# A change to a kernel

A Trainium2 kernel in Tile for eight cores. Each change is traced through the code before it is run; then its result is given, and at the end why.

## The inputs

From the reference program:

~~~python
kernel_name = 'mk_decoder_postln_d1_seqx_r8_10f5de'
~~~

The reference program's inputs, by name, type and shape, before any split over the cores:

~~~text
x: bfloat16 [16, 128, 128]
ctx_1024: bfloat16 [16, 77, 128]
L0_attn_W1: bfloat16 [128, 128]
L0_attn_W2: bfloat16 [128, 128]
L0_attn_W3: bfloat16 [128, 128]
L0_attn_Wo: bfloat16 [128, 128]
L0_xattn_Wq: bfloat16 [128, 128]
L0_ffn_gate_w: bfloat16 [128, 8]
L0_ffn_w1s: bfloat16 [8, 128, 512]
L0_ffn_w2s: bfloat16 [8, 512, 128]
L0_ffn_w3s: bfloat16 [8, 128, 512]
~~~

## The kernel

This version passes the check below. Lines that stand in the diff are not repeated here, as marked.

~~~python
import math
import numpy as np
import ml_dtypes
import concourse.bass as bass
import concourse.tile as tile
from concourse import mybir
from concourse.replica_groups import get_cc_xor_peer_info
BF = mybir.dt.bfloat16
F32 = mybir.dt.float32
HF = mybir.dt.float16
U32 = mybir.dt.uint32
ACTF = mybir.ActivationFunctionType
# ... lines 13 to 39 stand in the diff
    cos, sin = np.cos(fr), np.sin(fr)
    order = np.array([8 * r + c for c in range(8) for r in range(16)])
    cosT, sinT = cos[order].T, sin[order].T
# ... lines 43 to 357 stand in the diff
                k = (rank * ndma) % len(bits)
# ... lines 359 to 366 stand in the diff
~~~

## The check

Each version is built for the chip and then run in the instruction-level simulator with its race detector on. The run must end, and the outputs must be finite and agree with the reference within bounds. A version can fail by a data race, a semaphore race, a deadlock, NaN or inf, wrong values, a read of memory that it has not written, or a refusal by the build. The simulator fills memory that was never written with NaN and refuses most reads of bytes that still belong to an earlier tile. Tile gives a tile its slot at its first write; tiles of one tag take their slots in the order in which the code first writes them, while other ready work may be reordered; a deadlock over slots is found when the kernel is built.

## Change 1, to the kernel above

~~~diff
--- before.py
+++ after.py
@@ -13,27 +13,33 @@
 ALU = mybir.AluOpType
 AX = mybir.AxisListType
 POOL = mybir.EngineType.Pool
+PE = mybir.EngineType.PE
+ACT = mybir.EngineType.Activation
+DVE = mybir.EngineType.DVE
 NB = 2
 S = 128
 D = 128
 LK = 77
 NE = 8
 EPS = 1e-5
-C_ID, C_R, C_TQ, C_TK, C_MK = 0, 128, 384, 512, 640
-C_N = 640 + LK + 1
+C_PM, C_MK, C_BM, C_I16, C_IO = 0, 128, 206, 214, 230
+C_N = 238
 def input_shard_spec():
     cores = ("core_a", "core_b", "hbm")
     return {"x": (cores, None, None), "ctx_1024": (cores, None, None)}
 def _consts():
     t = np.zeros((128, C_N), np.float32)
-    t[:, C_ID:C_ID + 128] = np.eye(128)
     for c in range(8):
-        for d in range(16):
-            t[16 * c + d, C_R + 32 * c + d] = 1.0
-            if d % 2 == 0:
-                t[16 * c + d + 1, C_R + 32 * c + 16 + d] = -1.0
-            else:
-                t[16 * c + d - 1, C_R + 32 * c + 16 + d] = 1.0
+        for r in range(16):
+            t[8 * r + c, C_PM + 16 * c + r] = 1.0
+        t[16 * c:16 * c + 16, C_BM + c] = 1.0
+    for p in range(128):
+        t[p, C_I16 + p % 16] = 1.0
+    t[:, C_IO:C_IO + 8] = np.arange(8)
+    q = np.arange(128)[:, None]
+    k = np.arange(LK)[None, :]
+    t[:, C_MK:C_MK + LK] = np.where(k <= q, 0.0, -1e30)
+    rope = np.zeros((128, 256), np.float32)
     inv = 1.0 / 10000.0 ** (np.arange(0, 16, 2, dtype=np.float32) / 16)
     pos = np.arange(128, dtype=np.float32)
     fr = np.repeat(pos[:, None] * inv[None, :], 2, axis=-1)
@@ -43,315 +49,33 @@
     for g in range(2):
         for blk in range(4):
             rows = slice(64 * g + 16 * blk, 64 * g + 16 * blk + 16)
-            t[rows, C_TQ:C_TQ + 128] = cosT if blk < 2 else sinT
-            t[rows, C_TK:C_TK + 128] = cosT if blk % 2 == 0 else sinT
-    q = np.arange(128)[:, None]
-    k = np.arange(LK)[None, :]
-    t[:, C_MK:C_MK + LK] = np.where(k <= q, 0.0, -1e30)
-    return t
+            rope[rows, 0:128] = cosT if blk < 2 else sinT
+            rope[rows, 128:256] = cosT if blk % 2 == 0 else sinT
+    return t, rope
 def kernel(tc: tile.TileContext, ins: dict, outs: list) -> None:
     nc = tc.nc
     out = outs[0]
-    tab = _consts()
+    tab, rope = _consts()
     cdram = nc.inline_tensor(tab.astype(ml_dtypes.bfloat16), name="ktab")
-    rdram = nc.inline_tensor(tab[:, C_TQ:C_TQ + 256].astype(np.float16), name="krope")
-    bmask = np.zeros((128, 8), np.float32)
-    for c in range(8):
-        bmask[16 * c:16 * c + 16, c] = 1.0
-    i16 = np.zeros((128, 16), np.float32)
-    for p in range(128):
-        i16[p, p % 16] = 1.0
-    small = nc.inline_tensor(
-        np.concatenate([bmask, i16, np.tile(np.arange(8), (128, 1))], 1).astype(ml_dtypes.bfloat16), name="ksmall")
+    rdram = nc.inline_tensor(rope.astype(np.float16), name="krope")
+    recv = nc.dram_tensor("recv", [NB, 8, 128, D], BF)
     import contextlib
     with contextlib.ExitStack() as st:
         sb = st.enter_context(tc.sbuf_pool(name="sb", bufs=1))
         wk = st.enter_context(tc.sbuf_pool(name="wk", bufs=3))
         pp = st.enter_context(tc.tile_pool(name="ps", bufs=1, space=bass.MemoryType.PSUM))
-        def ps(name, shape, bank, dt=F32):
-            return pp.tile(shape, dt, name=name, offset=bank * 2048)
-        nc.scalar.preload_act_table_set("natural_log_exp_and_others")
-        xs = sb.tile([128, NB, D], BF, name="xs")
-        ct = sb.tile([128, C_N], BF, name="ct")
-        rt = sb.tile([128, 256], HF, name="rt")
-        sm = sb.tile([128, 32], BF, name="sm")
-        w1 = sb.tile([128, 128], BF, name="w1")
-        w2 = sb.tile([128, 128], BF, name="w2")
-        w3 = sb.tile([128, 128], BF, name="w3")
-        wo = sb.tile([128, 128], BF, name="wo")
-        wq = sb.tile([128, 128], BF, name="wq")
-        cx = sb.tile([LK, NB, D], BF, name="cx")
-        gw = sb.tile([128, NE], BF, name="gw")
-        fw1 = sb.tile([128, NE, 512], BF, name="fw1")
-        fw3 = sb.tile([128, NE, 512], BF, name="fw3")
-        fw2 = sb.tile([128, NE, 4, 128], BF, name="fw2")
-        nc.sync.dma_start(out=xs[:], in_=ins["x"].rearrange("b s e -> s b e"))
-        nc.scalar.dma_start(out=ct[:], in_=cdram[:])
-        nc.sync.dma_start(out=w1[:], in_=ins["L0_attn_W1"][:, :])
-        nc.gpsimd.dma_start(out=w2[:], in_=ins["L0_attn_W2"][:, :])
-        nc.scalar.dma_start(out=w3[:], in_=ins["L0_attn_W3"][:, :])
-        nc.scalar.dma_start(out=rt[:], in_=rdram[:])
-        nc.sync.dma_start(out=sm[:], in_=small[:])
-        nc.sync.dma_start(out=wo[:], in_=ins["L0_attn_Wo"][:, :])
-        nc.gpsimd.dma_start(out=wq[:], in_=ins["L0_xattn_Wq"][:, :])
-        nc.sync.dma_start(out=cx[:], in_=ins["ctx_1024"].rearrange("b s e -> s b e"))
-        nc.gpsimd.dma_start(out=gw[:], in_=ins["L0_ffn_gate_w"][:, :])
-        w1r = ins["L0_ffn_w1s"].rearrange("e h i -> h e i")
-        w3r = ins["L0_ffn_w3s"].rearrange("e h i -> h e i")
-        w2r = ins["L0_ffn_w2s"].rearrange("e (p j) h -> p e j h", j=4)
-        for lo in (0, 4):
-            nc.sync.dma_start(out=fw1[:, lo:lo + 4], in_=w1r[:, lo:lo + 4])
-            nc.sync.dma_start(out=fw3[:, lo:lo + 4], in_=w3r[:, lo:lo + 4])
-            nc.sync.dma_start(out=fw2[:, lo:lo + 4], in_=w2r[:, lo:lo + 4])
-        recv = sb.tile([128, 8, NB, D], BF, name="recv")
-        mine = sb.tile([128, NB, D], BF, name="mine")
-        nc.gpsimd.memset(recv[:], 0.0)
-        cc_cm = tc.collective(replica_groups=[list(range(8))], shared_outs=[recv[:]], sems=NB)
-        cc = st.enter_context(cc_cm)
-        ident = ct[:, C_ID:C_ID + 128]
-        nm = [sb.tile([128, 2, 64], BF, name=f"nm{b}") for b in range(NB)]
-        vaug = [sb.tile([128, 8, 32], HF, name=f"vaug{b}") for b in range(NB)]
-        vx = sb.tile([LK, NB, D], HF, name="vx")
+        cc = st.enter_context(tc.collective(replica_groups=[list(range(8))], shared_outs=[recv[:]], sems=NB))
+        with tc.manual_schedule(engines={PE, ACT, DVE, POOL}):
+            mine = _compute(tc, nc, ins, out, sb, wk, pp, cdram, rdram)
         for b in range(NB):
-            nc.gpsimd.memset(nm[b][:], 0.0)
-            nc.gpsimd.memset(vaug[b][:], 1.0)
-        idf = sb.tile([128, 128], F32, name="idf")
-        gwf = sb.tile([128, NE], F32, name="gwf")
-        io8 = sb.tile([128, NE], F32, name="io8")
-        mm = nc.tensor.matmul
-        xT_p = ps("xT_p", [128, NB, 128], 6)
-        for b in range(NB):
-            mm(xT_p[:, b], lhsT=xs[:, b], rhs=ident, start=True, stop=True)
-        xT = sb.tile([128, NB, 128], BF, name="xT")
-        nc.vector.tensor_copy(xT[:], xT_p[:])
-        wcq_p = ps("wcq_p", [128, 8, 2, 2, 16], 7)
-        wck_p = ps("wck_p", [128, 8, 2, 32], 0)
-        R = ct[:, C_R:C_R + 256].rearrange("p (c t d) -> p c t d", c=8, t=2)
-        for t in range(2):
-            mm(wcq_p[:, :, t], lhsT=w1[:], rhs=R[:, :, t].unsqueeze(2).to_broadcast([128, 8, 2, 16]),
-               start=True, stop=True)
-        mm(wck_p[:], lhsT=w2[:], rhs=R.rearrange("p c t d -> p c (t d)").unsqueeze(2).to_broadcast([128, 8, 2, 32]),
-           start=True, stop=True)
-        wc = sb.tile([128, 2, 8, 64], BF, name="wc")
-        nc.scalar.copy(wc[:, 0].rearrange("p c m -> p (c m)"), wcq_p[:].rearrange("p c t u d -> p (c t u d)"))
-        nc.vector.tensor_copy(wc[:, 1].rearrange("p c m -> p (c m)"), wck_p[:].rearrange("p c u m -> p (c u m)"))
-        qs, ks, ST = [], [], []
-        tq = rt[:, 0:128].unsqueeze(1).to_broadcast([128, 4, 128])
-        tk = rt[:, 128:256].unsqueeze(1).to_broadcast([128, 4, 128])
-        for b in range(NB):
-            qk = ps(f"qk{b}", [128, 2, 4, 8, 16], 2 + 2 * b)
-            for w in range(2):
-                for c in range(8):
-                    lt = wc[:, w, c]
-                    for g in range(2):
-                        mm(qk[64 * g:64 * g + 64, w, :, c, :], lhsT=lt, rhs=xT[:, b, 64 * g:64 * g + 64],
-                           start=(c == 0), stop=(c == 7), skip_group_check=True)
-            q = sb.tile([128, 4, 128], HF, name=f"q{b}")
-            k = sb.tile([128, 4, 128], HF, name=f"k{b}")
-            nc.vector.tensor_tensor(q[:].rearrange("p i (r c) -> p i c r", c=8), qk[:, 0],
-                                    tq.rearrange("p i (c r) -> p i c r", c=8), ALU.mult)
-            nc.vector.tensor_tensor(k[:], qk[:, 1].rearrange("p i c r -> p i (c r)"), tk, ALU.mult)
-            qs.append(q)
-            ks.append(k)
-        nmT, E = [], []
-        for b in range(NB):
-            s_p = ps(f"s{b}", [128, 2, 4, 128], 0 if b == 0 else 2)
-            for i in range(4):
-                for g in range(2):
-                    sl = slice(64 * g, 64 * g + 64)
-                    mm(s_p[:, g, i], lhsT=qs[b][sl, i], rhs=ks[b][sl, i], start=True, stop=True)
-            nc.vector.tensor_reduce(nm[b][:, :, 0:4], s_p[:], axis=AX.X, op=ALU.max, negate=True)
-        prep = ps("prep", [128, 4, 128], 6)
-        mm(prep[:, 0], lhsT=w3[:], rhs=ident, start=True, stop=True)
-        mm(prep[:, 1], lhsT=wo[:], rhs=ident, start=True, stop=True)
-        mm(prep[:, 2], lhsT=wq[:], rhs=ident, start=True, stop=True)
-        mm(prep[:, 3], lhsT=wq[:], rhs=wq[:], start=True, stop=True)
-        wT = sb.tile([128, 3, 128], BF, name="wT")
-        G = sb.tile([128, 128], HF, name="G")
-        nc.scalar.copy(wT[:], prep[:, 0:3])
-        nc.scalar.mul(G[:], prep[:, 3], 1.0 / math.sqrt(D))
-        vt_p = ps("vt_p", [128, 256], 7)
-        mm(vt_p[:], lhsT=wT[:, 0], rhs=xT[:].rearrange("p b s -> p (b s)"), start=True, stop=True)
-        vt = sb.tile([128, NB, 8, 16], HF, name="vt")
-        nc.scalar.copy(vt[:].rearrange("p b h r -> p (b h r)"), vt_p[:])
-        vexp = [sb.tile([128, 8, 8, 16], HF, name=f"vexp{b}") for b in range(NB)]
-        for b in range(NB):
-            nc.gpsimd.tensor_tensor(
-                vexp[b][:], vt[:, b].unsqueeze(2).to_broadcast([128, 8, 8, 16]),
-                sm[:, 0:8].unsqueeze(1).unsqueeze(3).to_broadcast([128, 8, 8, 16]), ALU.mult)
-        for b in range(NB):
-            v_p = ps(f"v_p{b}", [128, 8, 16], 7)
-            for h in range(8):
-                mm(v_p[:, h], lhsT=vexp[b][:, h].rearrange("p c r -> p (c r)"), rhs=sm[:, 8:24], start=True, stop=True)
-            nc.scalar.copy(vaug[b][:, :, 0:16], v_p[:])
-        ctx_p = ps("ctx_p", [128, NB, LK], 6)
-        for b in range(NB):
-            mm(ctx_p[:, b], lhsT=cx[:, b], rhs=ct[0:LK, C_ID:C_ID + LK], start=True, stop=True)
-        ctxT = sb.tile([128, NB, LK], BF, name="ctxT")
-        nc.scalar.copy(ctxT[:], ctx_p[:])
-        gc_p = ps("gc_p", [128, NB, LK], 6)
-        mm(gc_p[:], lhsT=G[:], rhs=ctxT[:], start=True, stop=True)
-        GC = sb.tile([128, NB, LK], HF, name="GC")
-        nc.scalar.copy(GC[:], gc_p[:])
-        vx_p = ps("vx_p", [LK, NB, D], 6)
-        for b in range(NB):
-            mm(vx_p[:, b], lhsT=ctxT[:, b], rhs=wT[:, 2], start=True, stop=True)
-        nc.scalar.copy(vx[:], vx_p[:])
-        nc.gpsimd.tensor_copy(idf[:], ident)
-        nc.gpsimd.tensor_copy(gwf[:], gw[:])
-        nc.gpsimd.tensor_copy(io8[:], sm[:, 24:32])
-        for b in range(NB):
-            t_p = ps(f"t{b}", [128, 2, 4, 128], 4 if b == 0 else 0)
-            for i in range(4):
-                for g in range(2):
-                    sl = slice(64 * g, 64 * g + 64)
-                    mm(t_p[:, g, i], lhsT=ks[b][sl, i], rhs=qs[b][sl, i], start=(i == 0), stop=False, skip_group_check=True)
-            nt_p = ps(f"nt_p{b}", [128, 128], 6 + b)
-            mm(nt_p[:], lhsT=nm[b][:].rearrange("p g i -> p (g i)"), rhs=ident, start=True, stop=True)
-            nt = sb.tile([128, 128], BF, name=f"nt{b}")
-            nc.scalar.copy(nt[:], nt_p[:])
-            for i in range(4):
-                for g in range(2):
-                    sl = slice(64 * g, 64 * g + 64)
-                    sel = ct[sl, C_ID + 64 * g + i:C_ID + 64 * g + i + 1].to_broadcast([64, 128])
-                    mm(t_p[:, g, i], lhsT=sel, rhs=nt[sl, :], start=False, stop=True, skip_group_check=True)
-            e = sb.tile([128, 2, 4, 128], HF, name=f"e{b}")
-            nc.scalar.activation(e[:], t_p[:], ACTF.Exp, scale=1.0 / math.sqrt(8.0))
-            E.append(e)
-        def ln_stats(b, src, nm_):
-            s6 = wk.tile([128, 6], F32, name=f"s6{nm_}{b}")
-            mv = wk.tile([128, 2], F32, name=f"mv{nm_}{b}")
-            lg = wk.tile([128, 1], F32, name=f"lg{nm_}{b}")
-            rs = wk.tile([128, 1], F32, name=f"rs{nm_}{b}")
-            nc.vector.bn_stats(s6[:], src)
-            nc.vector.bn_aggr(mv[:], s6[:])
-            nc.scalar.activation(lg[:], mv[:, 1:2], ACTF.Ln, bias=epst[:, 0:1])
-            nc.scalar.activation(rs[:], lg[:], ACTF.Exp, scale=-0.5)
-            return mv, rs
-        epst = sb.tile([128, 1], F32, name="epst")
-        nc.vector.memset(epst[:], EPS)
-        x1f, x1b = [], []
-        for b in range(NB):
-            o_p = ps(f"o_p{b}", [128, 8, 32], 6 + b)
-            for h in range(8):
-                mm(o_p[:, h, 0:17], lhsT=E[b][:, h // 4, h % 4], rhs=vaug[b][:, h, 0:17], start=True, stop=True)
-            ri = wk.tile([128, 8], F32, name=f"ri{b}")
-            nc.vector.reciprocal(ri[:], o_p[:, :, 16])
-            o2 = wk.tile([128, 8, 16], HF, name=f"o2{b}")
-            nc.vector.tensor_tensor(o2[:], o_p[:, :, 0:16], ri[:].unsqueeze(2).to_broadcast([128, 8, 16]), ALU.mult)
-            r_p = ps(f"r_p{b}", [128, 128], 6 + b)
-            mm(r_p[:], lhsT=ident, rhs=xs[:, b], start=True, stop=False)
-            mm(r_p[:], lhsT=wT[:, 1], rhs=o2[:].rearrange("p h d -> p (h d)"), start=False, stop=True)
-            mv, rs = ln_stats(b, r_p[:], "a")
-            xb_ = wk.tile([128, 128], HF, name=f"x1b{b}")
-            nc.vector.tensor_scalar(xb_[:], r_p[:], mv[:, 0:1], rs[:, 0:1], ALU.subtract, ALU.mult)
-            x1b.append(xb_)
-            x1f.append(xb_)
-        x2f = sb.tile([128, NB, D], F32, name="x2f")
-        x2T = sb.tile([128, NB, 128], HF, name="x2T")
-        x2Tf = sb.tile([128, NB, 128], F32, name="x2Tf")
-        for b in range(NB):
-            xt_p = ps(f"x1T_p{b}", [128, 128], 6 + b)
-            mm(xt_p[:], lhsT=x1b[b][:], rhs=ident, start=True, stop=True)
-            x1T = wk.tile([128, 128], HF, name=f"x1T{b}")
-            nc.scalar.copy(x1T[:], xt_p[:])
-            sc_p = ps(f"sc_p{b}", [128, LK], 6 + b)
-            mm(sc_p[:], lhsT=ident, rhs=ct[:, C_MK:C_MK + LK], start=True, stop=False)
-            mm(sc_p[:], lhsT=x1T[:], rhs=GC[:, b], start=False, stop=True)
-            nx = wk.tile([128, 1], F32, name=f"nx{b}")
-            nc.vector.tensor_reduce(nx[:], sc_p[:], axis=AX.X, op=ALU.max, negate=True)
-            pr = wk.tile([128, LK], HF, name=f"pr{b}")
-            sumx = wk.tile([128, 1], F32, name=f"sumx{b}")
-            nc.scalar.activation(pr[:], sc_p[:], ACTF.Exp, bias=nx[:, 0:1], accum_out=sumx[:, 0:1])
-            rx = wk.tile([128, 1], F32, name=f"rx{b}")
-            nc.vector.reciprocal(rx[:], sumx[:])
-            pt_p = ps(f"pt_p{b}", [LK, 128], 6 + b)
-            mm(pt_p[:], lhsT=pr[:], rhs=ident, start=True, stop=True)
-            pT = wk.tile([LK, 128], HF, name=f"pT{b}")
-            nc.scalar.copy(pT[:], pt_p[:])
-            pv_p = ps(f"pv_p{b}", [128, 128], 6 + b)
-            mm(pv_p[:], lhsT=pT[:], rhs=vx[:, b], start=True, stop=True)
-            t2 = wk.tile([128, 128], F32, name=f"t2{b}")
-            nc.vector.scalar_tensor_tensor(t2[:], pv_p[:], rx[:, 0:1], x1f[b][:], ALU.mult, ALU.add)
-            mv, rs = ln_stats(b, t2[:], "b")
-            nc.vector.tensor_scalar(x2f[:, b], t2[:], mv[:, 0:1], rs[:, 0:1], ALU.subtract, ALU.mult)
-            x2t_p = ps(f"x2t_p{b}", [128, 128], 6 + b)
-            nc.tensor.transpose(x2t_p[:], x2f[:, b], idf[:])
-            nc.vector.tensor_copy(x2T[:, b], x2t_p[:])
-            nc.scalar.copy(x2Tf[:, b], x2t_p[:])
-        nc.scalar.preload_act_table_set("silu_and_others")
-        comb = []
-        for b in range(NB):
-            lg_p = ps(f"lg_p{b}", [128, NE], 6 + b)
-            mm(lg_p[:], lhsT=x2Tf[:, b], rhs=gwf[:], start=True, stop=True)
-            lg = wk.tile([128, NE], F32, name=f"lgt{b}")
-            m8 = wk.tile([128, 8], F32, name=f"m8{b}")
-            i8 = wk.tile([128, 8], U32, name=f"i8{b}")
-            i8f = wk.tile([128, 8], F32, name=f"i8f{b}")
-            dd = wk.tile([128, 1], F32, name=f"dd{b}")
-            p1 = wk.tile([128, 2], F32, name=f"p1{b}")
-            ca = wk.tile([128, NE], F32, name=f"ca{b}")
-            cb = wk.tile([128, NE], F32, name=f"cb{b}")
-            cm = wk.tile([128, NE], F32, name=f"cm{b}")
-            nc.vector.tensor_copy(lg[:], lg_p[:])
-            nc.vector.max(m8[:], lg[:])
-            nc.vector.max_index(i8[:], m8[:], lg[:])
-            nc.vector.tensor_copy(i8f[:], i8[:])
-            nc.vector.tensor_tensor(dd[:], m8[:, 0:1], m8[:, 1:2], ALU.subtract)
-            th = wk.tile([128, 1], F32, name=f"th{b}")
-            nc.scalar.activation(th[:], dd[:], ACTF.Tanh, scale=0.5)
-            nc.vector.tensor_scalar(p1[:, 0:1], th[:], 0.5, 0.5, ALU.mult, ALU.add)
-            nc.vector.tensor_scalar(p1[:, 1:2], th[:], -0.5, 0.5, ALU.mult, ALU.add)
-            nc.vector.tensor_scalar(ca[:], io8[:], i8f[:, 0:1], p1[:, 0:1], ALU.is_equal, ALU.mult)
-            nc.vector.tensor_scalar(cb[:], io8[:], i8f[:, 1:2], p1[:, 1:2], ALU.is_equal, ALU.mult)
-            nc.vector.tensor_tensor(cm[:], ca[:], cb[:], ALU.add)
-            comb.append(cm)
-        acc = [x2f[:, b] for b in range(NB)]
-        x2Tm = x2T[:].rearrange("p b s -> p (b s)")
-        pend = []
-        def second(e, hf, it, y_p):
-            for b in range(NB):
-                for j in range(2):
-                    mm(y_p[:, b], lhsT=it[:, j, 128 * b:128 * b + 128], rhs=fw2[:, e, 2 * hf + j],
-                       start=(hf == 0 and b == 0 and j == 0), stop=(hf == 1 and j == 1), skip_group_check=True)
-            if hf == 1:
-                for b in range(NB):
-                    a = wk.tile([128, 128], F32, name=f"acc{b}")
-                    nc.vector.scalar_tensor_tensor(a[:], y_p[:, b], comb[b][:, e:e + 1], acc[b], ALU.mult, ALU.add)
-                    acc[b] = a[:]
-        n = 0
-        y_p = None
-        for e in range(NE):
-            y_p = ps(f"y{e}", [128, NB, 128], 4 + e % 2)
-            for hf in range(2):
-                h1 = ps(f"h1_{e}_{hf}", [128, 2, 256], n % 2)
-                h3 = ps(f"h3_{e}_{hf}", [128, 2, 256], 2 + n % 2)
-                n += 1
-                for j in range(2):
-                    mm(h1[:, j], lhsT=fw1[:, e, 2 * hf + j::4], rhs=x2Tm, start=True, stop=True)
-                for j in range(2):
-                    mm(h3[:, j], lhsT=fw3[:, e, 2 * hf + j::4], rhs=x2Tm, start=True, stop=True)
-                sl = wk.tile([128, 2, 256], BF, name="sl")
-                it = wk.tile([128, 2, 256], BF, name="it")
-                nc.scalar.activation(sl[:], h1[:], ACTF.Silu)
-                nc.vector.tensor_tensor(it[:], h3[:], sl[:], ALU.mult)
-                pend.append((e, hf, it, y_p))
-                if len(pend) > 1:
-                    second(*pend.pop(0))
-        while pend:
-            second(*pend.pop(0))
-        nc.scalar.preload_act_table_set("natural_log_exp_and_others")
-        for b in range(NB):
-            mv, rs = ln_stats(b, acc[b], "c")
-            nc.vector.tensor_scalar(mine[:, b], acc[b], mv[:, 0:1], rs[:, 0:1], ALU.subtract, ALU.mult)
-            nc.sync.dma_start(out=out[b], in_=mine[:, b])
+            nc.scalar.dma_start(out=out[b], in_=mine[:, b])
         ndma = 4
         for arm in tc.SwitchCoreId(engines=[POOL], n=128):
             rank = arm.logical % 8
             if rank == 0:
                 cc.wait_entry_barrier(synchronizes=[recv[:]])
                 for b in range(NB):
-                    cc.wait_inc(cc.sems[b], 7 * ndma, acquire=[recv[:, :, b]])
+                    cc.wait_inc(cc.sems[b], 7 * ndma, acquire=[recv[b]])
             else:
                 peer = get_cc_xor_peer_info(arm.logical, rank)
                 bits = [i for i in range(16) if peer.peer_dma_mask >> i & 1]
@@ -359,8 +83,383 @@
                 use = (bits + bits)[k:k + ndma]
                 mask = sum(1 << i for i in use)
                 for b in range(NB):
-                    cc.remote_dma(recv[:, rank, b], mine[:, b], remote_sem=cc.sems[b],
+                    cc.remote_dma(recv[b, rank], mine[:, b], remote_sem=cc.sems[b],
                                   pid=peer.peer_pid, routing_id=peer.peer_routing_id, dma_engine_mask=mask)
-        orr = out.rearrange("(r b) s h -> b s r h", b=NB)
+        orr = out.rearrange("(r b) (q s) h -> b r q (s h)", b=NB, q=16)
         for b in range(NB):
-            nc.sync.dma_start(out=orr[b][:, 1:8], in_=recv[:, 1:8, b])
+            nc.sync.dma_start(out=orr[b][1:8], in_=recv[b, 1:8].rearrange("r (q s) h -> r q (s h)", q=16))
+def _compute(tc, nc, ins, out, sb, wk, pp, cdram, rdram):
+    mm = nc.tensor.matmul
+    V, A, G_ = nc.vector, nc.scalar, nc.gpsimd
+    def ps(name, shape, bank, dt=F32):
+        return pp.tile(shape, dt, name=name, offset=bank * 2048)
+    def T(name, shape, dt):
+        return sb.tile(shape, dt, name=name)
+    xs = T("xs", [128, NB, D], BF)
+    ct = T("ct", [128, C_N], BF)
+    rt = T("rt", [128, 256], HF)
+    w1, w2, w3, wo, wq = (T(n, [128, 128], BF) for n in ("w1", "w2", "w3", "wo", "wq"))
+    cx = T("cx", [LK, NB, D], BF)
+    gw = T("gw", [128, NE], BF)
+    fw1 = T("fw1", [128, NE, 512], BF)
+    fw3 = T("fw3", [128, NE, 512], BF)
+    fw2 = T("fw2", [128, NE, 4, 128], BF)
+    ident = T("ident", [128, 128], BF)
+    R = T("R", [128, 8, 2, 16], BF)
+    nm = [T(f"nm{b}", [128, 2, 64], BF) for b in range(NB)]
+    vaug = [T(f"vaug{b}", [128, 8, 32], HF) for b in range(NB)]
+    epst = T("epst", [128, 1], F32)
+    half = T("half", [128, 1], F32)
+    nc.sync.dma_start(out=w1[:], in_=ins["L0_attn_W1"][:, :])
+    A.dma_start(out=w2[:], in_=ins["L0_attn_W2"][:, :])
+    nc.sync.dma_start(out=xs[:], in_=ins["x"].rearrange("b s e -> s b e"))
+    A.preload_act_table_set("natural_log_exp_and_others")
+    A.dma_start(out=w3[:], in_=ins["L0_attn_W3"][:, :])
+    nc.sync.dma_start(out=rt[:], in_=rdram[:])
+    A.dma_start(out=ct[:], in_=cdram[:])
+    nc.sync.dma_start(out=cx[:], in_=ins["ctx_1024"].rearrange("b s e -> s b e"))
+    w1r = ins["L0_ffn_w1s"].rearrange("e h i -> h e i")
+    w3r = ins["L0_ffn_w3s"].rearrange("e h i -> h e i")
+    w2r = ins["L0_ffn_w2s"].rearrange("e (p j) h -> p e j h", j=4)
+    G_.memset(ident[:], 0.0)
+    G_.affine_select(out=ident[:], in_=ident[:], compare_op=ALU.not_equal, fill=1.0, base=0,
+                     pattern=[[-1, 128]], channel_multiplier=1)
+    G_.dma_start(out=wq[:], in_=ins["L0_xattn_Wq"][:, :])
+    G_.dma_start(out=wo[:], in_=ins["L0_attn_Wo"][:, :])
+    G_.dma_start(out=gw[:], in_=ins["L0_ffn_gate_w"][:, :])
+    for lo in (0, 4):
+        nc.sync.dma_start(out=fw1[:, lo:lo + 4], in_=w1r[:, lo:lo + 4])
+        nc.sync.dma_start(out=fw3[:, lo:lo + 4], in_=w3r[:, lo:lo + 4])
+        nc.sync.dma_start(out=fw2[:, lo:lo + 4], in_=w2r[:, lo:lo + 4])
+    V.memset(epst[:], EPS)
+    V.memset(half[:], -0.5)
+    for b in range(NB):
+        V.memset(nm[b][:], 0.0)
+        V.memset(vaug[b][:], 1.0)
+    idv = ident[:].rearrange("p (c d two) -> p c d two", c=8, two=2)
+    R1 = R[:, :, 1].rearrange("p c (d two) -> p c d two", two=2)
+    V.tensor_copy(R[:, :, 0], ident[:].rearrange("p (c d) -> p c d", c=8))
+    V.tensor_scalar(R1[:, :, :, 0], idv[:, :, :, 1], -1.0, None, ALU.mult)
+    V.tensor_copy(R1[:, :, :, 1], idv[:, :, :, 0])
+    wcq_p = ps("wcq_p", [128, 8, 2, 2, 16], 7)
+    wck_p = ps("wck_p", [128, 8, 2, 32], 0)
+    for t in range(2):
+        mm(wcq_p[:, :, t], lhsT=w1[:], rhs=R[:, :, t].unsqueeze(2).to_broadcast([128, 8, 2, 16]),
+           start=True, stop=True)
+    mm(wck_p[:], lhsT=w2[:], rhs=R[:].rearrange("p c t d -> p c (t d)").unsqueeze(2).to_broadcast([128, 8, 2, 32]),
+       start=True, stop=True)
+    xT_p = ps("xT_p", [128, 4, 128], 6)
+    for b in range(NB):
+        mm(xT_p[:, b], lhsT=xs[:, b], rhs=ident[:], start=True, stop=True)
+    mm(xT_p[:, 2], lhsT=w3[:], rhs=ident[:], start=True, stop=True)
+    wc = T("wc", [128, 2, 8, 64], BF)
+    xT = T("xT", [128, NB, 128], BF)
+    w3T = T("w3T", [128, 128], BF)
+    A.copy(wc[:, 0].rearrange("p c m -> p (c m)"), wcq_p[:].rearrange("p c t u d -> p (c t u d)"))
+    V.tensor_copy(wc[:, 1].rearrange("p c m -> p (c m)"), wck_p[:].rearrange("p c u m -> p (c u m)"))
+    A.copy(xT[:], xT_p[:, 0:2])
+    A.copy(w3T[:], xT_p[:, 2])
+    qk = [ps(f"qk{b}", [128, 2, 4, 8, 16], 2 + 2 * b) for b in range(NB)]
+    def proj(b, w):
+        for c in range(8):
+            for g in range(2):
+                mm(qk[b][64 * g:64 * g + 64, w, :, c, :], lhsT=wc[:, w, c], rhs=xT[:, b, 64 * g:64 * g + 64],
+                   start=(c == 0), stop=(c == 7), skip_group_check=True)
+    for w in range(2):
+        proj(0, w)
+    vt_p = ps("vt_p", [128, 512], 7)
+    mm(vt_p[:, 0:256], lhsT=w3T[:], rhs=xT[:].rearrange("p b s -> p (b s)"), start=True, stop=True)
+    for w in range(2):
+        proj(1, w)
+    wst = T("wst", [128, 6], F32)
+    wmv = T("wmv", [128, 2], F32)
+    wqc = T("wqc", [128, 128], HF)
+    V.bn_stats(wst[:], wq[:])
+    V.bn_aggr(wmv[:], wst[:])
+    V.tensor_scalar(wqc[:], wq[:], wmv[:, 0:1], None, ALU.subtract)
+    prep = ps("prep", [128, 3, 128], 6)
+    mm(prep[:, 0], lhsT=wo[:], rhs=ident[:], start=True, stop=True)
+    mm(prep[:, 1], lhsT=wq[:], rhs=ident[:], start=True, stop=True)
+    mm(prep[:, 2], lhsT=wq[:], rhs=wqc[:], start=True, stop=True)
+    ctx_p = vt_p[:, 256:256 + NB * LK].rearrange("p (b k) -> p b k", b=NB)
+    for b in range(NB):
+        mm(ctx_p[:, b], lhsT=cx[:, b], rhs=ident[0:LK, 0:LK], start=True, stop=True)
+    tq = rt[:, 0:128].unsqueeze(1).to_broadcast([128, 4, 128])
+    tk = rt[:, 128:256].unsqueeze(1).to_broadcast([128, 4, 128])
+    qs = [T(f"q{b}", [128, 4, 128], HF) for b in range(NB)]
+    ks = [T(f"k{b}", [128, 4, 128], HF) for b in range(NB)]
+    raw = [[T(f"raw{b}{w}", [128, 4, 128], HF) for w in range(2)] for b in range(NB)]
+    flat = lambda b, w: qk[b][:, w].rearrange("p i c r -> p i (c r)")
+    vt = T("vt", [128, NB, 8, 16], HF)
+    V.tensor_tensor(qs[0][:], flat(0, 0), tq, ALU.mult)
+    A.copy(raw[0][1][:], flat(0, 1))
+    V.tensor_tensor(ks[0][:], raw[0][1][:], tk, ALU.mult)
+    A.copy(vt[:].rearrange("p b h r -> p (b h r)"), vt_p[:, 0:256])
+    for w in range(2):
+        A.copy(raw[1][w][:], flat(1, w))
+    vexp = [T(f"vexp{b}", [128, 8, 8, 16], HF) for b in range(NB)]
+    for b in range(NB):
+        G_.tensor_tensor(
+            vexp[b][:], vt[:, b].unsqueeze(2).to_broadcast([128, 8, 8, 16]),
+            ct[:, C_BM:C_BM + 8].unsqueeze(1).unsqueeze(3).to_broadcast([128, 8, 8, 16]), ALU.mult)
+    s_p = [ps(f"s{b}", [128, 2, 4, 128], 2 * b) for b in range(NB)]
+    def scores(b):
+        for i in range(4):
+            for g in range(2):
+                sl = slice(64 * g, 64 * g + 64)
+                mm(s_p[b][:, g, i], lhsT=qs[b][sl, i], rhs=ks[b][sl, i], start=True, stop=True)
+    def rmax(b, g):
+        V.tensor_reduce(nm[b][:, g, 0:4], s_p[b][:, g], axis=AX.X, op=ALU.max, negate=True)
+    wT = T("wT", [128, 2, 128], BF)
+    Gs = T("Gs", [128, 128], HF)
+    ctxT = T("ctxT", [128, NB, LK], BF)
+    GC = T("GC", [128, NB, LK], HF)
+    vx = T("vx", [LK, NB, D], HF)
+    wop = T("wop", [128, 128], BF)
+    A.copy(ctxT[:], ctx_p)
+    A.copy(wT[:], prep[:, 0:2])
+    A.mul(Gs[:], prep[:, 2], 1.0 / math.sqrt(D))
+    scores(0)
+    V.tensor_tensor(qs[1][:], raw[1][0][:], tq, ALU.mult)
+    rmax(0, 0)
+    V.tensor_tensor(ks[1][:], raw[1][1][:], tk, ALU.mult)
+    rmax(0, 1)
+    t_p = [ps(f"t{b}", [128, 2, 4, 128], 4 if b == 0 else 0) for b in range(NB)]
+    pb = [None, None]
+    nt = [T(f"nt{b}", [128, 128], BF) for b in range(NB)]
+    E = [T(f"e{b}", [128, 2, 4, 128], HF) for b in range(NB)]
+    def scoresT(b):
+        for i in range(4):
+            for g in range(2):
+                sl = slice(64 * g, 64 * g + 64)
+                mm(t_p[b][:, g, i], lhsT=ks[b][sl, i], rhs=qs[b][sl, i], start=(i == 0), stop=False,
+                   skip_group_check=True)
+    def nmT(b, g):
+        sl = slice(64 * g, 64 * g + 64)
+        mm(pb[b][sl, 0:128], lhsT=nm[b][:, g], rhs=ident[:], start=True, stop=True)
+        A.copy(nt[b][sl], pb[b][sl, 0:128])
+    def addmax(b, g):
+        sl = slice(64 * g, 64 * g + 64)
+        for i in range(4):
+            sel = ident[sl, 64 * g + i:64 * g + i + 1].to_broadcast([64, 128])
+            mm(t_p[b][:, g, i], lhsT=sel, rhs=nt[b][sl, :], start=False, stop=True, skip_group_check=True)
+        A.activation(E[b][:, g], t_p[b][:, g], ACTF.Exp, scale=1.0 / math.sqrt(8.0))
+    def vmm(b):
+        for h in range(8):
+            mm(pb[b][:, 128 + 16 * h:144 + 16 * h], lhsT=vexp[b][:, h].rearrange("p c r -> p (c r)"),
+               rhs=ct[:, C_I16:C_I16 + 16], start=True, stop=True)
+        A.copy(vaug[b][:, :, 0:16], pb[b][:, 128:256].rearrange("p (h d) -> p h d", h=8))
+    pb[0] = ps("pb0", [128, 512], 6)
+    scores(1)
+    scoresT(0)
+    nmT(0, 0)
+    gc_p = vt_p[:, 0:NB * LK].rearrange("p (b k) -> p b k", b=NB)
+    mm(gc_p, lhsT=Gs[:], rhs=ctxT[:], start=True, stop=True)
+    mm(vt_p[:, 256:384], lhsT=ct[:, C_PM:C_PM + 128], rhs=wT[:, 0], start=True, stop=True)
+    addmax(0, 0)
+    A.copy(GC[:], gc_p)
+    A.copy(wop[:], vt_p[:, 256:384])
+    nmT(0, 1)
+    rmax(1, 0)
+    rmax(1, 1)
+    addmax(0, 1)
+    vmm(0)
+    for b in range(NB):
+        mm(vt_p[0:LK, 128 * b:128 * b + 128], lhsT=ctxT[:, b], rhs=wT[:, 1], start=True, stop=True)
+    A.copy(vx[:], vt_p[0:LK, 0:256].rearrange("p (b d) -> p b d", b=NB))
+    pb[1] = ps("pb1", [128, 512], 7)
+    scoresT(1)
+    for g in range(2):
+        nmT(1, g)
+    pa = [ps(f"pa{b}", [128, 512], 2 + b) for b in range(NB)]
+    x2b = [T(f"x2b{b}", [128, 128], HF) for b in range(NB)]
+    x2T = T("x2T", [128, NB, 128], HF)
+    comb = [T(f"cm{b}", [128, NE], F32) for b in range(NB)]
+    def chain(b):
+        o_p = pb[b][:, 256:512].rearrange("p (h d) -> p h d", h=8)
+        tl = lambda n, shape, dt: T(f"{n}{b}", shape, dt)
+        z, zT_p = pa[b][:, 0:128], pa[b][:, 128:256]
+        sc = pb[b][:, 0:LK]
+        for h in range(8):
+            mm(o_p[:, h, 0:17], lhsT=E[b][:, h // 4, h % 4], rhs=vaug[b][:, h, 0:17], start=True, stop=True)
+        mm(z, lhsT=ident[:], rhs=xs[:, b], start=True, stop=False, skip_group_check=True)
+        mm(zT_p, lhsT=xs[:, b], rhs=ident[:], start=False, stop=False, skip_group_check=True)
+        mm(sc, lhsT=ident[:], rhs=ct[:, C_MK:C_MK + LK], start=True, stop=False)
+        yield
+        ri = tl("ri", [128, 8], F32)
+        o2 = tl("o2", [128, 128], HF)
+        V.reciprocal(ri[:], o_p[:, :, 16])
+        V.tensor_tensor(o2[:].rearrange("p (h d) -> p h d", h=8), o_p[:, :, 0:16],
+                        ri[:].unsqueeze(2).to_broadcast([128, 8, 16]), ALU.mult)
+        yield
+        zT = tl("zT", [128, 128], HF)
+        mm(zT_p, lhsT=o2[:], rhs=wop[:], start=False, stop=True, skip_group_check=True)
+        mm(z, lhsT=wop[:], rhs=o2[:], start=False, stop=True, skip_group_check=True)
+        A.copy(zT[:], zT_p)
+        s6, mv, lg, rs = (tl("sa", [128, 6], F32), tl("ma", [128, 2], F32), tl("la", [128, 1], F32),
+                          tl("ra", [128, 1], F32))
+        V.bn_stats(s6[:], z)
+        V.bn_aggr(mv[:], s6[:])
+        yield
+        mm(sc, lhsT=zT[:], rhs=GC[:, b], start=False, stop=True)
+        A.activation(lg[:], mv[:, 1:2], ACTF.Ln, bias=epst[:, 0:1])
+        A.activation(rs[:], lg[:], ACTF.Exp, scale=-0.5)
+        yield
+        mx = tl("mx", [128, 1], F32)
+        nx = tl("nx", [128, 1], F32)
+        V.tensor_reduce(mx[:], sc, axis=AX.X, op=ALU.max, negate=True)
+        V.tensor_tensor(nx[:], mx[:], rs[:], ALU.mult)
+        yield
+        pr = tl("pr", [128, LK], HF)
+        sumx = tl("sumx", [128, 1], F32)
+        A.activation(pr[:], sc, ACTF.Exp, bias=nx[:, 0:1], scale=rs[:, 0:1], accum_out=sumx[:, 0:1])
+        x1 = tl("x1", [128, 128], F32)
+        V.tensor_scalar(x1[:], z, mv[:, 0:1], rs[:, 0:1], ALU.subtract, ALU.mult)
+        yield
+        rx = tl("rx", [128, 1], F32)
+        pt_p = pb[b][0:LK, 128:256]
+        pT = tl("pT", [LK, 128], HF)
+        mm(pt_p, lhsT=pr[:], rhs=ident[:], start=True, stop=True)
+        V.reciprocal(rx[:], sumx[:])
+        A.copy(pT[:], pt_p)
+        yield
+        pv = pa[b][:, 256:384]
+        t2 = tl("t2", [128, 128], F32)
+        mm(pv, lhsT=pT[:], rhs=vx[:, b], start=True, stop=True)
+        V.scalar_tensor_tensor(t2[:], pv, rx[:, 0:1], x1[:], ALU.mult, ALU.add)
+        yield
+        s6, mv, lg, rs = (tl("sb", [128, 6], F32), tl("mb", [128, 2], F32), tl("lb", [128, 1], F32),
+                          tl("rb", [128, 1], F32))
+        V.bn_stats(s6[:], t2[:])
+        V.bn_aggr(mv[:], s6[:])
+        yield
+        A.activation(lg[:], mv[:, 1:2], ACTF.Ln, bias=epst[:, 0:1])
+        A.activation(rs[:], lg[:], ACTF.Exp, scale=-0.5)
+        yield
+        V.tensor_scalar(x2b[b][:], t2[:], mv[:, 0:1], rs[:, 0:1], ALU.subtract, ALU.mult)
+        yield
+        x2_p = pb[b][:, 256:384]
+        mm(x2_p, lhsT=x2b[b][:], rhs=ident[:], start=True, stop=True)
+        yield
+        if b == NB - 1:
+            A.preload_act_table_set("silu_and_others")
+        A.copy(x2T[:, b], x2_p)
+        yield
+    c0, c1 = chain(0), chain(1)
+    next(c0)
+    next(c0)
+    addmax(1, 0)
+    next(c0)
+    addmax(1, 1)
+    vmm(1)
+    next(c1)
+    done = object()
+    live = [c0, c1]
+    while live:
+        for c in list(live):
+            if next(c, done) is done:
+                live.remove(c)
+    def router(b):
+        lg_p = pb[b][:, 384:392]
+        mm(lg_p, lhsT=x2T[:, b], rhs=gw[:], start=True, stop=True)
+        tl = lambda n, shape, dt=F32: T(f"{n}{b}", shape, dt)
+        lg, m8, i8, i8f = tl("lgt", [128, NE]), tl("m8", [128, 8]), tl("i8", [128, 8], U32), tl("i8f", [128, 8])
+        dd, th, p1, ca, cb = tl("dd", [128, 1]), tl("th", [128, 1]), tl("p1", [128, 2]), tl("ca", [128, NE]), tl("cb", [128, NE])
+        io8 = tl("io8", [128, NE])
+        G_.tensor_copy(io8[:], ct[:, C_IO:C_IO + 8])
+        V.tensor_copy(lg[:], lg_p)
+        V.max(m8[:], lg[:])
+        V.max_index(i8[:], m8[:], lg[:])
+        G_.tensor_tensor(dd[:], m8[:, 0:1], m8[:, 1:2], ALU.subtract)
+        A.activation(th[:], dd[:], ACTF.Tanh, scale=0.5)
+        G_.tensor_copy(i8f[:], i8[:])
+        G_.tensor_scalar(p1[:, 0:1], th[:], 0.5, 0.5, ALU.mult, ALU.add)
+        G_.tensor_scalar(p1[:, 1:2], th[:], -0.5, 0.5, ALU.mult, ALU.add)
+        G_.tensor_scalar(ca[:], io8[:], i8f[:, 0:1], p1[:, 0:1], ALU.is_equal, ALU.mult)
+        G_.tensor_scalar(cb[:], io8[:], i8f[:, 1:2], p1[:, 1:2], ALU.is_equal, ALU.mult)
+        G_.tensor_tensor(comb[b][:], ca[:], cb[:], ALU.add)
+    mine = T("mine", [128, NB, D], BF)
+    acc = [x2b[b][:] for b in range(NB)]
+    units = ([(0, (0,)), (1, (0,)), (0, (1,)), (1, (1,))] + [(e, (0, 1)) for e in range(2, 6)]
+             + [(6, (0,)), (7, (0,)), (6, (1,)), (7, (1,))])
+    n = 0
+    def first(e, bs):
+        nonlocal n
+        nb = len(bs)
+        rhs = x2T[:, bs[0]:bs[0] + nb].rearrange("p b s -> p (b s)")
+        per = 4 // nb
+        its = []
+        for c0 in range(0, 4, per):
+            h1 = ps(f"h1_{n}", [128, per, 128 * nb], n % 2)
+            h3 = ps(f"h3_{n}", [128, per, 128 * nb], 4 + n % 2)
+            n += 1
+            for j in range(per):
+                mm(h1[:, j], lhsT=fw1[:, e, c0 + j::4], rhs=rhs, start=True, stop=True)
+            for j in range(per):
+                mm(h3[:, j], lhsT=fw3[:, e, c0 + j::4], rhs=rhs, start=True, stop=True)
+            sl = wk.tile([128, per, 128 * nb], BF, name="sl")
+            it = wk.tile([128, per, 128 * nb], BF, name="it")
+            A.activation(sl[:], h1[:], ACTF.Silu)
+            V.tensor_tensor(it[:], h3[:], sl[:], ALU.mult)
+            its.append(it)
+            yield its, per
+    def second(e, bs, its, per, y_p, part):
+        nb = len(bs)
+        for k in range(nb):
+            for j in range(per):
+                mm(y_p[:, k], lhsT=its[part][:, j, 128 * k:128 * k + 128], rhs=fw2[:, e, part * per + j],
+                   start=(part == 0 and k == 0 and j == 0), stop=(part == 4 // per - 1 and j == per - 1),
+                   skip_group_check=True)
+    def evac(u, e, bs, y_p):
+        tail = e == 7 or (e == 6 and bs == (1,))
+        if tail:
+            for k, b in enumerate(bs):
+                a = wk.tile([128, 128], F32, name=f"acc{b}")
+                V.scalar_tensor_tensor(a[:], y_p[:, k], comb[b][:, e:e + 1], acc[b], ALU.mult, ALU.add)
+                acc[b] = a[:]
+            return
+        for k, b in enumerate(bs):
+            ysc = wk.tile([128, 128], F32, name=f"ysc{b}")
+            a = wk.tile([128, 128], F32, name=f"acc{b}")
+            A.activation(ysc[:], y_p[:, k], ACTF.Identity, scale=comb[b][:, e:e + 1])
+            G_.tensor_tensor(a[:], acc[b], ysc[:], ALU.add)
+            acc[b] = a[:]
+    def ln3_stats(b):
+        s6, mv, ve, rs = (T(f"sc{b}", [128, 6], F32), T(f"mc{b}", [128, 2], F32), T(f"vc{b}", [128, 1], F32),
+                          T(f"rc{b}", [128, 1], F32))
+        V.bn_stats(s6[:], acc[b])
+        V.bn_aggr(mv[:], s6[:])
+        if b == 0:
+            G_.tensor_scalar(ve[:], mv[:, 1:2], EPS, 1.0, ALU.add, ALU.mult)
+            G_.tensor_tensor(rs[:], ve[:], half[:], ALU.pow)
+        else:
+            A.activation(ve[:], mv[:, 1:2], ACTF.Ln, bias=epst[:, 0:1])
+            A.activation(rs[:], ve[:], ACTF.Exp, scale=-0.5)
+        return mv, rs
+    def ln3_norm(b, mv, rs):
+        V.tensor_scalar(mine[:, b], acc[b], mv[:, 0:1], rs[:, 0:1], ALU.subtract, ALU.mult)
+    router(0)
+    pend = []
+    stats0 = None
+    for u, (e, bs) in enumerate(units):
+        y_p = ps(f"y{u}", [128, len(bs), 128], 2 + u % 2)
+        part = 0
+        for its, per in first(e, bs):
+            pend.append((u, e, bs, list(its), per, y_p, part))
+            part += 1
+            if len(pend) > 1:
+                u_, e_, bs_, its_, per_, y_, part_ = pend.pop(0)
+                second(e_, bs_, its_, per_, y_, part_)
+                if part_ == 4 // per_ - 1:
+                    evac(u_, e_, bs_, y_)
+                    if (e_, bs_) == (7, (0,)):
+                        stats0 = ln3_stats(0)
+        if u == 1:
+            router(1)
+    A.preload_act_table_set("natural_log_exp_and_others")
+    u_, e_, bs_, its_, per_, y_, part_ = pend.pop(0)
+    ln3_norm(0, *stats0)
+    second(e_, bs_, its_, per_, y_, part_)
+    evac(u_, e_, bs_, y_)
+    ln3_norm(1, *ln3_stats(1))
+    return mine
~~~

### Trace

1. Inventory, in diff order.
 - Constants: `C_ID`, `C_R`, `C_TQ`, `C_TK` go; `C_PM` 0-127, `C_MK` 128-205, `C_BM` 206-213, `C_I16` 214-229, `C_IO` 230-237 come. The rope table gets its own array.
 - `recv` moves from an SBUF tile with a memset to `nc.dram_tensor("recv", [NB, 8, 128, D], BF)`.
 - The compute moves into `_compute` under `tc.manual_schedule(engines={PE, ACT, DVE, POOL})`, with new PSUM packing (`vt_p`, `pb`, `pa`), a permuted q order, a centred `wqc`, an fp16 router input, split MoE units, and a GpSimd `pow`.
 - Tail: `acquire=[recv[b]]`, remote writes into `recv[b, rank]`, output copies from `recv[b, 1:8]`.

2. Constants. 206 = 128+77+1; 206+8 = 214; 214+16 = 230; 230+8 = 238 = `C_N`. The mask read `C_MK:C_MK + LK` ends at 205, clear of `C_BM`. `ident` is built by a GpSimd memset and `affine_select`: where p-j is 0, fill 1. For R, an even column d needs -1 in row d+1: `R1[...,0] = -idv[...,1]` takes -ident column d+1. An odd column takes ident column d-1. Both match the removed loop.

3. Does the q order still agree? `qs` is now in (c r) order, the order of `tq`. Rows of `o2` are therefore 16c+r. `wop` = PM^T times wo^T, with PM[8r+c, 16c+r] = 1, so row 16c+r of `wop` is row 8r+c of wo^T. The contraction over that row gives the old result. `zT_p` uses `lhsT=o2, rhs=wop`, the transpose of `z`. The order closes.

4. Cross-attention now uses uncentred `zT`. `prep[:, 2]`[m,n] = sum_k wq[k,m]·wqc[k,n]; n is the centred index. `gc_p` has `lhsT=Gs`, so its partition is n, the index contracted with `zT`. Subtracting the mean of z is thereby folded in. The factor 1/std comes through `scale=rs[:, 0:1]`, and `nx` = -max·rs agrees with it. A masked entry is -1e30·rs, whose exp is 0.

5. Are fixed PSUM banks reused too early?
 - Banks 0-1: `wck_p`, `s0`, `t1`, then h1. Banks 2-3: `qk0`, `s1`, `pa`, then y. Banks 4-5: `qk1`, `t0`, then h3. Bank 6: `xT_p`, `prep`, `pb0`. Bank 7: `wcq_p`, `vt_p`, `pb1`.
 - Each last read precedes the next first write in code: `raw[1]` copies before `scoresT(0)`, `rmax(0,1)` before `scoresT(1)`, `rmax(1,1)` before `chain` writes `pa`, `A.copy(vx...)` before `pb1`'s first write.
 - Program order on the four engines thus follows producer order, and no cycle of slots appears.

6. Accumulation bits. The Trainium skill's PSUM page says a start matmul clears the bits of the whole bank on its quadrants, and that a matmul without it overwrites where bits are clear.
 - In `pa`, `z` starts, `zT_p` has `start=False` and overwrites, then both accumulate. `pv` starts only after both are complete; the data of `z` stays.
 - In `pb[b]`, `sc` opens after the eight `o_p` starts and closes in the third segment; `pt_p` starts later. `vmm(1)` precedes `next(c1)`. No foreign start falls inside a group.
 - In `y_p`, only part 0, k 0, j 0 starts; k=1 finds clear bits and overwrites.

7. Same-bank readers. `A.copy(zT[:], zT_p)` and `V.bn_stats(s6[:], z)` touch one bank of one tile, and such a pair is a collision on the chip. Tile serializes any same-bank pair of two engines within a tensor, which closes it.

8. MoE loop. u=0 is (0,(0,)): per 4, one part, h1 [128,4,128] = 512 fp32. At u=1 unit 0 is popped and evacuated with `comb[0]`; then `router(1)`. At u=2 unit 1, also batch 0, is popped. At u=3 unit 2, the first of batch 1, finds `comb[1]` written. Middle units have per 2, two parts, `fw2` index `part*2+j`. At u=10 unit 9, (7,(0,)), is popped and `ln3_stats(0)` runs. u=11 is left in `pend` and popped at the end. y banks alternate, and y of u-2 is evacuated before y of u is first written. `it` has three slots, at most one pending plus the one in work.

9. Operands. GpSimd instructions read only SBUF, such as `vt`, `ct`, `m8`, `th`, `ysc`, `acc`, `half`. `pow` of (var+EPS) with -0.5 gives 1/std; the Trainium skill does not say whether GpSimd takes `pow`, and nothing printed forbids it. Identity is a filler in every table set, as the ScalarE page says of cheap functions. The natural-log set is preloaded after the last Silu.

10. Router precision: logits use fp16 `x2T` and bf16 `gw`, formerly fp32 from `x2f`. The rounding is about 3e-4 of a logit. The earlier version already carried fp16 `x1b` and `e` errors into x2, so near ties were already open. The risk is small.

11. Who writes `recv` before it is read? On rank 0 each of seven peers writes `recv[b, rank]`; `wait_inc(cc.sems[b], 7 * ndma, acquire=[recv[b]])` waits for 28 and acquires the block. The read is `recv[b, 1:8]`; block 0 is never read. On ranks 1 to 7 nothing writes local `recv`, yet all ranks run the last copies; the removed memset covered those reads. Could this fail the check? The bytes go by DMA straight to rows 2 to 15 of `out` on those ranks and no engine computes with them. In the passing version these rows are zeros there, which cannot agree with a full reference, so those rows are not compared. What remains is whether the simulator objects to a DMA copying unwritten DRAM; the printed lines do not decide it.

12. The copy shapes: `orr[b][1:8]` is [7,16,1024], and so is the source. A remote write moves [128,128] both sides. Own rows go to `out[b]`, disjoint from blocks 1 to 7.

13. Forecast: the arithmetic, banks and loop order hold. The riskiest new access is the copy from `recv[b, 1:8]`: on rank 0 the `acquire=[recv[b]]` line closes it, while on the others it moves unwritten bytes into rows the comparison evidently skips. A pass is likelier than not, with unwritten or NaN bytes as the main alternative.

Verdict before the run: it passes the check (chance of passing: 60 in 100).

### Result

The version produced NaN or inf.

~~~text
concourse.bass_interp.WorkerFailure: Worker process crashed during simulation: 6 (exit code 1)
Worker 6 raised bass_rust.NonfiniteError: recv has 114688 nan elements, 100%
~~~

## Trying a fix

Step 11 found it: worker 6 receives nothing, so `recv[b, 1:8]` there is unwritten; 114688 = 7·128·128 elements, all NaN, are one copy's source. A repair must supply the zeros that the removed memset gave, before the collective opens, so peers' writes come later.

~~~diff
--- before.py
+++ after.py
@@ -65,4 +65,7 @@
         wk = st.enter_context(tc.sbuf_pool(name="wk", bufs=3))
         pp = st.enter_context(tc.tile_pool(name="ps", bufs=1, space=bass.MemoryType.PSUM))
+        zr = sb.tile([128, NB * 8, D], BF, name="zr")
+        nc.gpsimd.memset(zr[:], 0.0)
+        nc.sync.dma_start(out=recv[:].rearrange("b r s h -> s (b r) h"), in_=zr[:])
         cc = st.enter_context(tc.collective(replica_groups=[list(range(8))], shared_outs=[recv[:]], sems=NB))
         with tc.manual_schedule(engines={PE, ACT, DVE, POOL}):
~~~

Every core now writes all 16 blocks of `recv` before the last copies, so these read zeros or, on rank 0, received rows. The tile `zr` adds 4 KiB per partition, which is little. The main new risk is that the collective's ready signal might not wait for a DMA into plain DRAM, giving a race with the peers' writes on rank 0. Wrong values that the NaN error hid are a second risk. Chance of passing: 70 in 100.

The patched version passed the check.

The run confirms that writing `recv` before the copies cures the unwritten read. It does not show a chip's behaviour, as none ran the patched version. The fill exceeds the need: block 0 is never copied out, and rank 0's arrivals replace the rest. The cause's "before the collective opens" is no requirement on ranks 1 to 7, where a fill ordered before the copies would do. That worker 6 is such a rank is likely, not printed.

## Why change 1 failed

The deciding rule comes from the check's text: unwritten memory holds NaN, and a version can fail by a read of it. The message names the copy's source `recv`, which shows that a DMA that only moves such bytes is covered too, whether or not the rows it fills are compared.

Before the change, `nc.gpsimd.memset(recv[:], 0.0)` gave every rank's copy written bytes. In the patched version the DMA from `zr` does so. On ranks 1 to 7 it only puts zeros where no result is formed, as the old memset did.

The objection is the simulator's: on a chip, ranks 1 to 7 of change 1 would copy whatever bytes `recv` held into rows that hold zeros in the passing kernel (not run).

The trace in hindsight. Step 11 reached the place and then let it go. It noted "yet all ranks run the last copies; the removed memset covered those reads", then reasoned that the rows are not compared and closed with "the printed lines do not decide it". The check's text names finiteness of the outputs separately from agreement with the reference, and its list of failures names a read of memory that the version has not written. The printed text thus supported a forecast of failure. The doubt was carried into step 13, yet a pass was still ranked first.

Step 6 also misplaces one event: the matmul that closes `sc`, `mm(sc, lhsT=zT[:], rhs=GC[:, b], start=False, stop=True)`, stands in the fourth segment of `chain`, not the third. Its conclusion holds, since `pt_p` starts in the seventh. Step 11 is also loose in saying that `wait_inc` waits for 28: the call only declares the count, and the later copy out of `recv[b]`, the buffer named in `acquire=`, is what waits. Its conclusion for rank 0 holds. The trace named no second fault, and the run of the patched version showed none.

To carry over. When a receive buffer moves and its clearing write is removed, check on every rank, not only the receiving one, who writes the bytes that the common tail copies. In this check a copy must not read unwritten bytes, even for rows that the comparison skips.
